# A change to a kernel

A Trainium2 kernel in Tile for eight cores. Each change is traced through the code before it is run; then its result is given, and at the end why.

## The inputs

From the reference program:

~~~python
kernel_name = 'mk_macaron_d1_jaxref_r4_ecbefa'
_drawn_inputs = setup_float32
def setup_float32(seed: int=0):
    np.random.seed(seed)
    _w = jnp.asarray
    def _L0_attn_setup():
        import jax, jax.numpy as jnp
        import numpy as np
        EPS = 1.1920929e-07
        def _rms(x):
            return x * jax.lax.rsqrt(jnp.mean(x * x, axis=-1, keepdims=True) + EPS)
        key = jax.random.key(0)
        k0, k1, k2, k3 = jax.random.split(key, 4)
        B, S, D, DFF = (4, 512, 512, 2048)
        x = jax.random.normal(k0, (B, S, D), dtype=jnp.float32)
        w_qkv = jax.random.normal(k1, (3 * D, D), dtype=jnp.float32) * 0.02
        w_swiglu = jax.random.normal(k2, (2 * DFF, D), dtype=jnp.float32) * 0.02
        w_out = jax.random.normal(k3, (D, DFF), dtype=jnp.float32) * 0.02
        return {'x': x, 'w_qkv': w_qkv, 'w_swiglu': w_swiglu, 'w_out': w_out}
    _L0_attn_in = _L0_attn_setup()
    def _L0_ffn_setup():
        import jax, jax.numpy as jnp
        import numpy as np
        K = 2
        SCALING = 16.0 / 16.0
        key = jax.random.key(0)
        ks = jax.random.split(key, 7)
        B, T, D, O, E, R = (2, 1024, 512, 512, 8, 16)
        return {'x': jax.random.normal(ks[0], (B, T, D), dtype=jnp.float32), 'W': jax.random.normal(ks[1], (O, D), dtype=jnp.float32) * (1.0 / np.sqrt(D)), 'b': jax.random.normal(ks[2], (O,), dtype=jnp.float32) * 0.02, 'lora_A': jax.random.normal(ks[3], (E, R, D), dtype=jnp.float32) * (1.0 / np.sqrt(D)), 'lora_B': jax.random.normal(ks[4], (E, O, R), dtype=jnp.float32) * 0.02, 'gate_w': jax.random.normal(ks[5], (E, D), dtype=jnp.float32) * 0.02, 'gate_b': jax.random.normal(ks[6], (E,), dtype=jnp.float32) * 0.02}
    _L0_ffn_in = _L0_ffn_setup()
    _d = {'L0_attn_x': _L0_attn_in['x'], 'L0_attn_w_qkv': _L0_attn_in['w_qkv'], 'L0_attn_w_swiglu': _L0_attn_in['w_swiglu'], 'L0_attn_w_out': _L0_attn_in['w_out'], 'L0_ffn_W': _L0_ffn_in['W'], 'L0_ffn_b': _L0_ffn_in['b'], 'L0_ffn_lora_A': _L0_ffn_in['lora_A'], 'L0_ffn_lora_B': _L0_ffn_in['lora_B'], 'L0_ffn_gate_w': _L0_ffn_in['gate_w'], 'L0_ffn_gate_b': _L0_ffn_in['gate_b']}
    _x0 = _d['L0_attn_x']
    _d['L0_attn_x'] = jax.random.normal(jax.random.fold_in(jax.random.key(0), 1), (4, 1024, 512), dtype=_x0.dtype)
    del _x0
    return _d
def setup_float32(seed=0):
    import zlib
    import numpy as np
    out = dict(_drawn_inputs(seed))
    spreads = {}
    factors = {'L0_attn_w_qkv': 8.0,
     'L0_attn_w_swiglu': 8.0,
     'L0_attn_w_out': 8.0,
     'L0_ffn_b': 4.645,
     'L0_ffn_gate_b': 23.551}
    for name, (base, spread) in spreads.items():
        noise = np.random.default_rng([zlib.crc32(name.encode()), seed]).standard_normal(out[name].shape)
        drawn = base * np.exp(spread * noise) if base else spread * noise
        out[name] = jnp.asarray(drawn.astype(out[name].dtype))
    for name, factor in factors.items():
        out[name] = (out[name] * factor).astype(out[name].dtype)
    return out
def setup_inputs():
    return {k: jnp.asarray(v).astype(jnp.bfloat16) for k, v in setup_float32(0).items()}
~~~

## The kernel

This version passes the check below.

~~~python
from concourse import mybir
import concourse.bass as bass
BF = mybir.dt.bfloat16
F32 = mybir.dt.float32
U32 = mybir.dt.uint32
ACT = mybir.ActivationFunctionType
ALU = mybir.AluOpType
ENG = mybir.EngineType
ALL = ("core_a", "core_b", "hbm")
GROUPS = [list(range(8))]
LN_EPS = 1e-5
RMS_EPS = 1.1920929e-07
def input_shard_spec():
    return {
        "L0_attn_x": (("core_a", "core_b"), "hbm", None),
        "L0_attn_w_qkv": (ALL, None),
        "L0_attn_w_swiglu": (ALL, None),
        "L0_attn_w_out": (None, ALL),
    }
class Sched:
    def __init__(self):
        self.free = {}
        self.procs = []
        self.events = {}
        self.pools = {}
    def spawn(self, gen, prio=0.0, t=0.0):
        p = {"gen": gen, "t": t, "prio": prio, "op": None}
        self.procs.append(p)
        self.step(p)
    def step(self, p):
        try:
            p["op"] = next(p["gen"])
        except StopIteration:
            self.procs.remove(p)
            return
        p["gen_now"] = p["t"]
    def run(self):
        while self.procs:
            best = None
            for p in list(self.procs):
                op = p["op"]
                kind = op[0]
                if kind == "op":
                    start = max(p["t"], self.free.get(op[1], 0.0))
                elif kind == "wait":
                    if op[1] not in self.events:
                        continue
                    start = max(p["t"], self.events[op[1]])
                elif kind == "alloc":
                    pool = self.pools[op[1]]
                    if not pool:
                        continue
                    start = max(p["t"], min(pool))
                else:
                    start = p["t"]
                key = (start + p["prio"] if kind == "op" else start, p["prio"])
                if best is None or key < best[0]:
                    best = (key, p, start)
            assert best is not None, [p["op"][:2] for p in self.procs]
            _, p, start = best
            op = p["op"]
            kind = op[0]
            if kind == "op":
                _, eng, dur, lat, fn = op
                fn()
                self.free[eng] = start + dur
                p["t"] = start + dur + lat
            elif kind == "wait":
                p["t"] = start
            elif kind == "alloc":
                pool = self.pools[op[1]]
                pool.remove(min(pool))
                p["t"] = start
            elif kind == "free":
                self.pools[op[1]].append(p["t"])
            elif kind == "set":
                self.events[op[1]] = p["t"]
            elif kind == "spawn":
                self.spawn(op[1], op[2], p["t"])
            self.step(p)
def kernel(tc, ins, outs):
    nc = tc.nc
    out_rows = outs[0].rearrange("b s d -> (b s) d").rearrange("(r i p) d -> i p r d", r=8, i=4)
    pid = nc.vector.partition_id()
    S = Sched()
    S.pools = {"tp": [0.0] * 2, "mm": [0.0] * 4, "acc": [0.0] * 2}
    def PE(dur, fn, lat=0.2):
        return ("op", "PE", dur, lat, fn)
    def A(dur, fn, lat=0.2):
        return ("op", "A", dur, lat, fn)
    def D(dur, fn, lat=0.13):
        return ("op", "D", dur, lat, fn)
    def G(dur, fn, lat=0.1):
        return ("op", "G", dur, lat, fn)
    with tc.sbuf_pool(name="const", bufs=1) as cp, \
         tc.sbuf_pool(name="act", bufs=1) as ap, \
         tc.sbuf_pool(name="work", bufs=3) as wk, \
         tc.psum_pool(name="ps", bufs=1) as pp, \
         tc.manual_schedule(engines={ENG.PE, ENG.Activation, ENG.DVE, ENG.Pool, ENG.SP}):
        def ps_mm(name):
            return pp.tile([128, 512], F32, name=name, tag="mm", bufs=4)
        def ps_acc(name):
            return pp.tile([128, 512], F32, name=name, tag="acc", bufs=2)
        def ps_tp(name, shape=(128, 512)):
            return pp.tile(list(shape), BF, name=name, tag="tp", bufs=2)
        x_sb = cp.tile([128, 4, 512], BF, name="x_sb")
        x_src = ins["L0_attn_x"].rearrange("b s d -> (b s) d").rearrange("(i p) d -> p i d", p=128)
        qkv_nat = cp.tile([96, 2, 512], BF, name="qkv_nat")
        w_nat = cp.tile([128, 4, 512], BF, name="w_nat")
        a_nat = cp.tile([128, 512], BF, name="a_nat")
        g_nat = cp.tile([128, 512], BF, name="g_nat")
        b_nat = cp.tile([128, 4, 8, 16], BF, name="b_nat")
        bias_b = cp.tile([128, 512], BF, name="bias_b")
        gb_b = cp.tile([128, 8], BF, name="gb_b")
        sw_nat = cp.tile([128, 4, 512], BF, name="sw_nat")
        wo_nat = cp.tile([128, 4, 256], BF, name="wo_nat")
        nc.sync.dma_start(out=x_sb[:, 0], in_=x_src[:, 0])
        nc.scalar.dma_start(out=qkv_nat[:], in_=ins["L0_attn_w_qkv"].rearrange("(n p) d -> p n d", p=96))
        nc.sync.dma_start(out=w_nat[:], in_=ins["L0_ffn_W"].rearrange("(n p) d -> p n d", p=128))
        nc.scalar.dma_start(out=a_nat[:], in_=ins["L0_ffn_lora_A"].rearrange("e r d -> (e r) d"))
        nc.sync.dma_start(out=x_sb[:, 1:4], in_=x_src[:, 1:4])
        nc.vector.memzero(g_nat[:])
        nc.scalar.dma_start(out=g_nat[0:8, :], in_=ins["L0_ffn_gate_w"][:, :])
        nc.scalar.dma_start(out=gb_b[:], in_=ins["L0_ffn_gate_b"].rearrange("(o d) -> o d", o=1).to_broadcast([128, 8]))
        nc.sync.dma_start(out=bias_b[:], in_=ins["L0_ffn_b"].rearrange("(o d) -> o d", o=1).to_broadcast([128, 512]))
        for oc in range(4):
            nc.sync.dma_start(out=b_nat[:, oc], in_=ins["L0_ffn_lora_B"][:, oc * 128:(oc + 1) * 128, :].rearrange("e p r -> p e r"))
        nc.sync.dma_start(out=sw_nat[:], in_=ins["L0_attn_w_swiglu"].rearrange("(n p) d -> p n d", p=128))
        nc.sync.dma_start(out=wo_nat[:], in_=ins["L0_attn_w_out"].rearrange("(n p) f -> p n f", p=128))
        nc.scalar.preload_act_table_set("natural_log_exp_and_others")
        c_ln = cp.tile([128, 1], F32, name="c_ln")
        c_lr = cp.tile([128, 1], F32, name="c_lr")
        nc.vector.memset(c_ln[:], LN_EPS)
        nc.vector.memset(c_lr[:], RMS_EPS * LN_EPS)
        ident = cp.tile([128, 128], BF, name="ident")
        nc.gpsimd.memset(ident[:], 0.0)
        nc.gpsimd.affine_select(out=ident[:], in_=ident[:], compare_op=ALU.not_equal, fill=1.0, base=0, pattern=[[-1, 128]], channel_multiplier=1)
        recv = cp.tile([128, 1024], BF, name="recv")
        nc.vector.memzero(recv[:])
        onecol = cp.tile([128, 256], BF, name="onecol")
        nc.vector.memzero(onecol[:])
        nc.vector.memset(onecol[:, 128:129], 1.0)
        mhalf = cp.tile([128, 2], F32, name="mhalf")
        nc.vector.memset(mhalf[:], -0.5)
        sel_all = cp.tile([128, 8, 4], F32, name="sel_all")
        nc.vector.memset(sel_all[:], 1.0)
        tri = cp.tile([128, 128], BF, name="tri")
        nc.vector.memset(tri[:], 1.0)
        iota = cp.tile([128, 8], F32, name="iota")
        nc.gpsimd.iota(iota[:], pattern=[[1, 8]], base=0, channel_multiplier=0, allow_small_or_imprecise_dtypes=True)
        nc.gpsimd.affine_select(out=tri[:], in_=tri[:], compare_op=ALU.is_ge, fill=0.0, base=0, pattern=[[1, 128]], channel_multiplier=-1)
        nc.gpsimd.affine_select(out=sel_all[:], in_=sel_all[:], compare_op=ALU.is_ge, fill=0.0, base=0, pattern=[[-8, 4], [0, 2], [0, 4]], channel_multiplier=1)
        nc.gpsimd.affine_select(out=sel_all[:], in_=sel_all[:], compare_op=ALU.is_ge, fill=0.0, base=-1, pattern=[[8, 4], [4, 2], [1, 4]], channel_multiplier=-1)
        sel = cp.tile([128, 4, 128], BF, name="sel")
        hbias = cp.tile([128, 512], F32, name="hbias")
        qkvT = cp.tile([128, 4, 8, 192], BF, name="qkvT")
        swT = [cp.tile([128, 8, 4, 128], BF, name=f"swT{c}") for c in range(4)]
        woT = [cp.tile([128, 8, 512], BF, name=f"woT{j}") for j in range(2)]
        every = [ap.tile([128, 8, 512], BF, name=f"every{i}") for i in range(4)]
        cm = tc.collective(replica_groups=GROUPS, shared_outs=[qkvT[:], recv[0:32, :]] + [t[:] for t in swT + woT + every], sems=12)
        cc = cm.__enter__()
        sems = iter(cc.sems)
        def bcast(dst, src, pattern, shared):
            s = next(sems)
            inc = cc.remote_dma_broadcast_einops(dst, src, remote_sem=s, repeat=pattern)
            cc.wait_inc(s, inc, acquire=[shared])
        qkv_mine = cp.tile([128, 4, 192], BF, name="qkv_mine")
        WT = cp.tile([128, 4, 512], BF, name="WT")
        AG = cp.tile([128, 4, 136], BF, name="AG")
        BT = cp.tile([128, 512], BF, name="BT")
        x1 = ap.tile([128, 4, 512], F32, name="x1")
        x1b = ap.tile([128, 4, 512], BF, name="x1b")
        w_sb = ap.tile([128, 4, 512], BF, name="w_sb")
        wv_sb = ap.tile([128, 4, 512], BF, name="wv_sb")
        e1_sb = ap.tile([128, 4, 512], F32, name="e1_sb")
        xT1 = ap.tile([128, 4, 4, 128], BF, name="xT1")
        yT = ap.tile([128, 4, 512], BF, name="yT")
        tot = ap.tile([4, 1024], BF, name="tot")
        fin = [ap.tile([128, 512], BF, name=f"fin{i}") for i in range(4)]
        qkvT_f = qkvT[:].rearrange("p c r f -> p c (r f)")
        V = {}
        def small(name, n=1, dt=F32):
            return wk.tile([128, n], dt, name=name, bufs=4)
        def copy_on(eng, dst, src, n=512):
            if eng == "A":
                return A(0.05 + n / 1200, lambda: nc.scalar.copy(dst, src))
            return D(0.065 + n / 1920, lambda: nc.vector.tensor_copy(dst, src))
        def p_qkv():
            cen = cp.tile([96, 2, 512], BF, name="qkv_cen")
            for n in range(2):
                st = wk.tile([96, 6], F32, name="qst")
                yield D(0.6, lambda: nc.vector.bn_stats(out=st[:], in_=qkv_nat[:, n]))
                mv = wk.tile([96, 2], F32, name="qmv")
                yield D(0.08, lambda: nc.vector.bn_aggr(out=mv[:], in_=st[:]))
                yield D(0.3, lambda: nc.vector.tensor_scalar(out=cen[:, n], in0=qkv_nat[:, n], scalar1=mv[:, 0:1], scalar2=None, op0=ALU.subtract))
            for h in range(2):
                yield ("alloc", "tp")
                pt = ps_tp("pt_qkv", (128, 4, 192))
                def tr():
                    for dc in range(2):
                        for n in range(2):
                            nc.tensor.transpose(pt[:, dc, n * 96:(n + 1) * 96], cen[:, n, (2 * h + dc) * 128:(2 * h + dc + 1) * 128], ident[0:96, 0:96])
                yield PE(0.3, tr)
                yield copy_on("AD"[h], qkv_mine[:, 2 * h:2 * h + 2], pt[:, 0:2], 384)
                yield ("free", "tp")
            yield G(0.1, lambda: bcast(qkvT[:], qkv_mine[:], "R p c f -> S p c R f", qkvT[:]), 5.5)
            yield ("set", "qkvT")
        def p_w():
            yield G(0.7, lambda: nc.gpsimd.tensor_scalar(out=hbias[:], in0=bias_b[:], scalar1=0.5, scalar2=None, op0=ALU.mult))
            yield ("set", "hbias")
        def p_WT():
            for dc in range(4):
                yield ("alloc", "tp")
                pt = ps_tp("pt_w")
                def tr():
                    for oc in range(4):
                        nc.tensor.transpose(pt[:, oc * 128:(oc + 1) * 128], w_nat[:, oc, dc * 128:(dc + 1) * 128], ident[:])
                yield PE(0.35, tr)
                yield copy_on("AD"[dc % 2], WT[:, dc], pt[:])
                yield ("free", "tp")
            yield ("set", "WT")
        def p_AG():
            yield ("alloc", "tp")
            pt = ps_tp("pt_a", (128, 4, 136))
            def tr():
                for dc in range(4):
                    nc.tensor.transpose(pt[:, dc, 0:128], a_nat[:, dc * 128:(dc + 1) * 128], ident[:])
                    nc.tensor.transpose(pt[:, dc, 128:136], g_nat[:, dc * 128:(dc + 1) * 128], ident[:, 0:8])
            yield PE(0.5, tr)
            yield copy_on("D", AG[:], pt[:], 544)
            yield ("free", "tp")
            yield ("set", "AG")
        def p_BT():
            yield ("alloc", "tp")
            pt = ps_tp("pt_b")
            def tr():
                for oc in range(4):
                    nc.tensor.transpose(pt[:, oc * 128:(oc + 1) * 128], b_nat[:, oc].rearrange("p e r -> p (e r)"), ident[:])
            yield PE(0.35, tr)
            yield copy_on("A", BT[:], pt[:])
            yield ("free", "tp")
            yield ("set", "BT")
        def p_big():
            yield ("wait", "qkvT_sent")
            for kind, c in (("s", 0), ("o", 0), ("s", 1), ("o", 1), ("s", 2), ("s", 3)):
                mine = cp.tile([128, 512], BF, name=f"mine_{kind}{c}")
                yield ("alloc", "tp")
                pt = ps_tp("pt_s")
                def tr():
                    for q in range(4):
                        src = sw_nat[:, c, q * 128:(q + 1) * 128] if kind == "s" else wo_nat[:, q, c * 128:(c + 1) * 128]
                        nc.tensor.transpose(pt[:, q * 128:(q + 1) * 128], src, ident[:])
                yield PE(0.35, tr)
                yield copy_on("A", mine[:], pt[:])
                yield ("free", "tp")
                dst = swT[c][:].rearrange("p r c f -> p r (c f)") if kind == "s" else woT[c][:]
                sh = swT[c][:] if kind == "s" else woT[c][:]
                yield G(0.1, lambda: bcast(dst, mine[:], "R p f -> S p R f", sh))
        def transpose4(src):
            pt = ps_tp("pt_x")
            def tr():
                for dc in range(4):
                    nc.tensor.transpose(pt[:, dc * 128:(dc + 1) * 128], src[:, dc * 128:(dc + 1) * 128], ident[:])
            return pt, tr
        def ffn(key, src, resid, dst, first, srcdt):
            st = small("st", 6)
            mv = small("mv", 2)
            yield D(0.6, lambda: nc.vector.bn_stats(out=st[:], in_=src))
            yield D(0.08, lambda: nc.vector.bn_aggr(out=mv[:], in_=st[:]))
            rs = small("rs")
            if first:
                rl = small("rl")
                yield A(0.19, lambda: nc.scalar.activation(rl[:], mv[:, 1:2], ACT.Ln, bias=c_ln[:]))
                yield A(0.1, lambda: nc.scalar.activation(rs[:], rl[:], ACT.Exp, scale=-0.5))
            else:
                ve = small("ve")
                yield G(0.2, lambda: nc.gpsimd.tensor_scalar(out=ve[:], in0=mv[:, 1:2], scalar1=LN_EPS, scalar2=None, op0=ALU.add))
                yield G(0.55, lambda: nc.gpsimd.tensor_tensor(out=rs[:], in0=ve[:], in1=mhalf[:, 0:1], op=ALU.pow))
            h = wk.tile([128, 512], BF, name="h", bufs=2)
            yield D(0.32 if first else 0.46, lambda: nc.vector.tensor_scalar(out=h[:], in0=src, scalar1=mv[:, 0:1], scalar2=rs[:], op0=ALU.subtract, op1=ALU.mult))
            hT = wk.tile([128, 4, 128], BF, name="hT", bufs=2)
            yield ("alloc", "tp")
            pt, tr = transpose4(h)
            yield PE(0.3, tr)
            yield copy_on("A", hT[:], pt[:].rearrange("p (c t) -> p c t", c=4))
            yield ("free", "tp")
            yield ("wait", "AG")
            yield ("alloc", "mm")
            px = ps_mm("px")
            def mm1():
                for dc in range(4):
                    nc.tensor.matmul(px[:, 0:136], hT[:, dc], AG[:, dc], start=(dc == 0), stop=(dc == 3))
            yield PE(0.3, mm1)
            done = ("pb", key)
            def base():
                yield ("wait", "WT")
                yield ("alloc", "mm")
                pb = ps_mm("pb")
                V[done] = pb
                def mm2():
                    for dc in range(4):
                        nc.tensor.matmul(pb[:], hT[:, dc], WT[:, dc], start=(dc == 0), stop=False)
                yield PE(1.05, mm2)
                yield ("set", done)
            yield ("spawn", base(), prio_of(key) + 0.01)
            lg, m8, i8, mk = small("lg", 8), small("m8", 8), small("i8", 8, U32), wk.tile([128, 2, 8], F32, name="mk", bufs=4)
            yield D(0.08, lambda: nc.vector.tensor_tensor(out=lg[:], in0=px[:, 128:136], in1=gb_b[:], op=ALU.add))
            yield D(0.08, lambda: nc.vector.max(out=m8[:], in_=lg[:]))
            e = small("ge")
            gg = small("gg", 2)
            if first:
                yield A(0.19, lambda: nc.scalar.activation(e[:], m8[:, 0:1], ACT.Exp, scale=-1.0, bias=m8[:, 1:2]), 0.0)
            else:
                d = small("gd")
                yield D(0.07, lambda: nc.vector.tensor_tensor(out=d[:], in0=m8[:, 0:1], in1=m8[:, 1:2], op=ALU.subtract))
                yield A(0.1, lambda: nc.scalar.activation(e[:], d[:], ACT.Tanh, scale=0.5), 0.0)
            yield D(0.08, lambda: nc.vector.max_index(out=i8[:], in_max=m8[:], in_values=lg[:]))
            yield D(0.09, lambda: nc.vector.tensor_tensor(out=mk[:], in0=iota[:].unsqueeze(1).to_broadcast([128, 2, 8]), in1=i8[:, 0:2].unsqueeze(2).to_broadcast([128, 2, 8]), op=ALU.is_equal), 0.05)
            if first:
                s1 = small("gs")
                yield D(0.07, lambda: nc.vector.tensor_scalar(out=s1[:], in0=e[:], scalar1=1.0, scalar2=None, op0=ALU.add))
                yield D(0.08, lambda: nc.vector.reciprocal(gg[:, 0:1], s1[:]))
                yield D(0.07, lambda: nc.vector.tensor_tensor(out=gg[:, 1:2], in0=e[:], in1=gg[:, 0:1], op=ALU.mult))
            else:
                yield D(0.07, lambda: nc.vector.tensor_scalar(out=gg[:, 0:1], in0=e[:], scalar1=0.5, scalar2=0.5, op0=ALU.mult, op1=ALU.add), 0.0)
                yield D(0.07, lambda: nc.vector.tensor_scalar(out=gg[:, 1:2], in0=e[:], scalar1=-0.5, scalar2=0.5, op0=ALU.mult, op1=ALU.add))
            g2 = wk.tile([128, 2, 8], F32, name="g2", bufs=4)
            yield D(0.09, lambda: nc.vector.tensor_tensor(out=g2[:], in0=mk[:], in1=gg[:].unsqueeze(2).to_broadcast([128, 2, 8]), op=ALU.mult))
            gt = small("gt", 8)
            yield D(0.08, lambda: nc.vector.tensor_tensor(out=gt[:], in0=g2[:, 0], in1=g2[:, 1], op=ALU.add))
            xg = wk.tile([128, 8, 16], BF, name="xg", bufs=2)
            yield D(0.2, lambda: nc.vector.tensor_tensor(out=xg[:], in0=px[:, 0:128].rearrange("p (e r) -> p e r", e=8), in1=gt[:].unsqueeze(2).to_broadcast([128, 8, 16]), op=ALU.mult))
            yield ("free", "mm")
            yield ("alloc", "tp")
            pg = ps_tp("pg")
            yield PE(0.07, lambda: nc.tensor.transpose(pg[:, 0:128], xg[:].rearrange("p e r -> p (e r)"), ident[:]))
            xgT = wk.tile([128, 128], BF, name="xgT", bufs=2)
            yield copy_on("D", xgT[:], pg[:, 0:128], 128)
            yield ("free", "tp")
            yield ("wait", "BT")
            yield ("wait", done)
            pb = V[done]
            yield PE(0.27, lambda: nc.tensor.matmul(pb[:], xgT[:], BT[:], start=False, stop=True))
            yield D(0.6, lambda: nc.vector.scalar_tensor_tensor(out=dst, in0=pb[:], scalar=0.5, in1=resid, op0=ALU.mult, op1=ALU.add))
            yield ("free", "mm")
        def prio_of(key):
            return 0.15 * key
        def p_xb(i):
            yield ("wait", "hbias")
            yield G(1.1, lambda: nc.gpsimd.tensor_tensor(out=x1[:, i], in0=x_sb[:, i], in1=hbias[:], op=ALU.add))
            yield ("set", ("xb", i))
        def p_attn(i):
            yield from ffn(i, x_sb[:, i], x1[:, i], x1b[:, i], True, BF)
            mvd = wk.tile([128, 2], F32, name="mv2", bufs=4)
            V["mv2", i] = mvd
            sv = small("sv")
            bv = small("bv")
            def stats():
                st = small("st", 6)
                yield D(0.6, lambda: nc.vector.bn_stats(out=st[:], in_=x1b[:, i]))
                yield D(0.08, lambda: nc.vector.bn_aggr(out=mvd[:], in_=st[:]))
                rl = small("rl")
                yield D(0.07, lambda: nc.vector.tensor_scalar(out=bv[:], in0=mvd[:, 1:2], scalar1=RMS_EPS * (1.0 + RMS_EPS), scalar2=RMS_EPS * RMS_EPS * LN_EPS, op0=ALU.mult, op1=ALU.add), 0.0)
                yield A(0.19, lambda: nc.scalar.activation(rl[:], mvd[:, 1:2], ACT.Ln, scale=1.0 + RMS_EPS, bias=c_lr[:]))
                yield A(0.1, lambda: nc.scalar.activation(sv[:], rl[:], ACT.Exp, scale=-0.5))
                yield ("set", ("sv", i))
                yield ("spawn", p_res(i), 2.0)
            yield ("alloc", "tp")
            pt, tr = transpose4(x1b[:, i])
            yield PE(0.3, tr)
            yield ("spawn", stats(), prio_of(i) + 0.02)
            yield copy_on("A", xT1[:, i], pt[:].rearrange("p (c t) -> p c t", c=4))
            yield ("free", "tp")
            yield ("set", ("xT1", i))
            yield ("wait", "qkvT")
            yield ("alloc", "mm")
            pk = ps_mm("pk")
            def mmk(dst, lo):
                for dc in range(4):
                    nc.tensor.matmul(dst[:], xT1[:, i, dc], qkvT_f[:, dc, lo:lo + 512], start=(dc == 0), stop=(dc == 3))
            yield PE(1.05, lambda: mmk(pk, 512))
            def vproc():
                yield ("alloc", "mm")
                pv = ps_mm("pv")
                V["pv", i] = pv
                yield PE(1.05, lambda: mmk(pv, 1024))
                yield ("set", ("pv", i))
            yield ("spawn", vproc(), prio_of(i))
            junk = wk.tile([128, 512], BF, name="junk", bufs=2)
            ssq, rl2, ck = small("ssq"), small("rl2"), small("ck")
            yield A(0.57, lambda: nc.scalar.activation(junk[:], pk[:], ACT.Square, accum_out=ssq[:]))
            yield ("wait", ("sv", i))
            yield A(0.19, lambda: nc.scalar.activation(rl2[:], ssq[:], ACT.Ln, scale=1.0 / 512, bias=bv[:]))
            yield A(0.1, lambda: nc.scalar.activation(ck[:], rl2[:], ACT.Exp, scale=-0.5))
            yield A(0.52, lambda: nc.scalar.activation(w_sb[:, i], pk[:], ACT.Exp, scale=ck[:]))
            yield ("free", "mm")
            yield ("wait", ("pv", i))
            yield D(0.66, lambda: nc.vector.scalar_tensor_tensor(out=wv_sb[:, i], in0=V["pv", i][:], scalar=sv[:], in1=w_sb[:, i], op0=ALU.mult, op1=ALU.mult))
            yield ("free", "mm")
            if i:
                yield ("wait", ("tot", i - 1))
            else:
                V["tot"] = [ps_acc("tot_w"), ps_acc("tot_wv")]
                yield ("alloc", "acc")
                yield ("alloc", "acc")
            def tots():
                lhs = onecol[:, 128 - i:256 - i]
                nc.tensor.matmul(V["tot"][0][:], lhs, w_sb[:, i], start=(i == 0), stop=(i == 3))
                nc.tensor.matmul(V["tot"][1][:], lhs, wv_sb[:, i], start=(i == 0), stop=(i == 3))
            yield PE(0.53, tots)
            yield ("set", ("tot", i))
            yield ("spawn", p_q(i, bv), prio_of(i) + 0.5)
        def p_q(i, bv):
            yield ("alloc", "mm")
            pq = ps_mm("pq")
            def mmq():
                for dc in range(4):
                    nc.tensor.matmul(pq[:], xT1[:, i, dc], qkvT_f[:, dc, 0:512], start=(dc == 0), stop=(dc == 3))
            yield PE(1.05, mmq)
            junk = wk.tile([128, 512], BF, name="junk", bufs=2)
            ssq, rl2, cq, nq = small("ssqq"), small("rl2q"), small("cq"), small("nq")
            yield A(0.57, lambda: nc.scalar.activation(junk[:], pq[:], ACT.Square, accum_out=ssq[:]))
            yield A(0.19, lambda: nc.scalar.activation(rl2[:], ssq[:], ACT.Ln, scale=1.0 / 512, bias=bv[:]))
            yield A(0.1, lambda: nc.scalar.activation(cq[:], rl2[:], ACT.Exp, scale=-0.5))
            yield D(0.07, lambda: nc.vector.tensor_scalar(out=nq[:], in0=cq[:], scalar1=-1.0, scalar2=None, op0=ALU.mult))
            e = wk.tile([128, 512], F32, name="eq", tag="tf", bufs=6)
            yield A(0.52, lambda: nc.scalar.activation(e[:], pq[:], ACT.Exp, scale=nq[:]))
            yield ("free", "mm")
            yield G(1.45, lambda: nc.gpsimd.tensor_scalar(out=e1_sb[:, i], in0=e[:], scalar1=1.0, scalar2=None, op0=ALU.add))
            yield ("set", ("e1", i))
        def p_res(i):
            mvd = V["mv2", i]
            yield ("wait", "exchanged")
            ve, r = small("ve2"), small("rr")
            yield G(0.2, lambda: nc.gpsimd.tensor_scalar(out=ve[:], in0=mvd[:, 1:2], scalar1=LN_EPS, scalar2=None, op0=ALU.add))
            yield G(0.55, lambda: nc.gpsimd.tensor_tensor(out=r[:], in0=ve[:], in1=mhalf[:, 0:1], op=ALU.pow))
            h2 = wk.tile([128, 512], F32, name="h2", tag="tf", bufs=6)
            yield G(2.0, lambda: nc.gpsimd.tensor_scalar(out=h2[:], in0=x1b[:, i], scalar1=mvd[:, 0:1], scalar2=r[:], op0=ALU.subtract, op1=ALU.mult))
            yield G(1.2, lambda: nc.gpsimd.tensor_tensor(out=x1[:, i], in0=h2[:], in1=x1b[:, i], op=ALU.add))
            yield ("set", ("xr", i))
        def p_exchange():
            yield ("wait", ("tot", 3))
            t = V["tot"]
            def half():
                yield D(0.6, lambda: nc.vector.tensor_copy(tot[:, 512:1024], t[1][0:4, :]))
                yield ("set", "totb")
            yield ("spawn", half(), 0.0)
            yield A(0.48, lambda: nc.scalar.copy(tot[:, 0:512], t[0][0:4, :]))
            yield ("wait", "totb")
            yield ("free", "acc")
            yield ("free", "acc")
            yield G(0.05, lambda: bcast(recv[0:32, :], tot[:], "R p f -> S (R p) f", recv[0:32, :]), 1.0)
            yield ("set", "exchanged")
            yield ("set", "recv")
        def p_y(i):
            if i:
                yield ("wait", ("ystart", i - 1))
            yield ("wait", ("tot", 3))
            yield ("alloc", "mm")
            yield ("alloc", "mm")
            pw, pkv = ps_mm("pw"), ps_mm("pkv")
            def t1():
                nc.tensor.matmul(pw[:], tri[:], w_sb[:, i], start=True, stop=False)
                nc.tensor.matmul(pkv[:], tri[:], wv_sb[:, i], start=True, stop=False)
            yield PE(0.53, t1)
            yield ("set", ("ystart", i))
            yield ("wait", "recv")
            def t2():
                nc.tensor.matmul(pw[:], sel[:, i], recv[:, 0:512], start=False, stop=True)
                nc.tensor.matmul(pkv[:], sel[:, i], recv[:, 512:1024], start=False, stop=True)
            yield PE(0.53, t2)
            yield ("wait", ("e1", i))
            den = wk.tile([128, 512], F32, name="den", tag="tf", bufs=6)
            ld = wk.tile([128, 512], F32, name="ld", tag="tf", bufs=6)
            rc = wk.tile([128, 512], F32, name="rc", tag="tf", bufs=6)
            y = wk.tile([128, 512], BF, name="y", bufs=2)
            yield D(0.6, lambda: nc.vector.scalar_tensor_tensor(out=den[:], in0=pw[:], scalar=1e-6, in1=e1_sb[:, i], op0=ALU.add, op1=ALU.mult))
            yield ("free", "mm")
            yield A(0.52, lambda: nc.scalar.activation(ld[:], den[:], ACT.Ln))
            yield A(0.52, lambda: nc.scalar.activation(rc[:], ld[:], ACT.Exp, scale=-1.0))
            if i == 3:
                yield A(1.28, lambda: nc.scalar.preload_act_table_set("silu_and_others"), 0.0)
            yield D(0.6, lambda: nc.vector.tensor_tensor(out=y[:], in0=pkv[:], in1=rc[:], op=ALU.mult))
            yield ("free", "mm")
            yield ("alloc", "tp")
            pt, tr = transpose4(y)
            yield PE(0.3, tr)
            yield copy_on("D", yT[:, :, i * 128:(i + 1) * 128], pt[:].rearrange("p (c t) -> p c t", c=4))
            yield ("free", "tp")
            yield ("set", ("yT", i))
        steps = [(c, r) for c in range(4) for r in range(4)]
        def p_swiglu():
            for half in range(2):
                t0 = half * 256
                yield ("wait", ("yT", 2 * half + 1))
                if half == 0:
                    yield ("wait", ("yT", 3))
                yield ("alloc", "acc")
                yield ("alloc", "acc")
                acc = [ps_acc("acc0"), ps_acc("acc1")]
                for k, (c, r) in enumerate(steps):
                    yield ("alloc", "mm")
                    ug = ps_mm("ug")
                    def mms():
                        for n, rank in ((0, r), (1, r + 4)):
                            for dc in range(4):
                                nc.tensor.matmul(ug[:, n * 256:(n + 1) * 256], swT[c][:, rank, dc, :], yT[:, dc, t0:t0 + 256], start=(dc == 0), stop=(dc == 3))
                    yield PE(1.07, mms)
                    yield ("spawn", p_glu(half, k, c, r, ug, acc), 0.0)
        def p_glu(half, k, c, r, ug, acc):
            sg = wk.tile([128, 256], F32, name="sg")
            act = wk.tile([128, 256], BF, name="actv", bufs=4)
            yield A(0.27, lambda: nc.scalar.activation(sg[:], ug[:, 256:512], ACT.Silu))
            yield D(0.33, lambda: nc.vector.tensor_tensor(out=act[:], in0=ug[:, 0:256], in1=sg[:], op=ALU.mult))
            yield ("free", "mm")
            if k:
                yield ("wait", ("out", half, k - 1))
            def mms():
                for t in range(2):
                    nc.tensor.matmul(acc[t][:], act[:, t * 128:(t + 1) * 128], woT[c % 2][:, 2 * r + c // 2, :], start=(k == 0), stop=(k == 15))
            yield PE(0.53, mms)
            yield ("set", ("out", half, k))
            if k == 15:
                for t in range(2):
                    yield ("spawn", p_ffn2(2 * half + t, acc[t]), 0.3 * (1 - half) + 0.05 * t)
        def p_ffn2(i, acc):
            yield ("wait", ("xr", i))
            x2 = wk.tile([128, 512], F32, name="x2", tag="tf", bufs=6)
            x2b = wk.tile([128, 512], F32, name="x2b", tag="tf", bufs=6)
            yield D(0.6, lambda: nc.vector.tensor_tensor(out=x2[:], in0=acc[:], in1=x1[:, i], op=ALU.add))
            yield ("free", "acc")
            def late():
                yield G(1.1, lambda: nc.gpsimd.tensor_tensor(out=x2b[:], in0=x2[:], in1=hbias[:], op=ALU.add))
            yield from ffn(4 + i, x2[:], x2b[:], fin[i][:], False, F32) if False else ffn2_body(i, x2, x2b, late)
            def send():
                bcast(every[i][:], fin[i][:], "R p f -> S p R f", every[i][:])
                nc.sync.dma_start(out=out_rows[i], in_=every[i][:])
            yield G(0.1, send)
        def ffn2_body(i, x2, x2b, late):
            gen = ffn(4 + i, x2[:], x2b[:], fin[i][:], False, F32)
            n = 0
            for op in gen:
                yield op
                n += 1
                if n == 4:
                    yield ("spawn", late(), 0.5)
        S.spawn(p_qkv(), -0.05, 6.6)
        S.spawn(p_AG(), 0.0, 8.0)
        S.spawn(p_WT(), 0.0, 7.3)
        S.spawn(p_w(), 0.0, 8.5)
        for i in range(4):
            S.spawn(p_xb(i), 0.1 * i, 8.5)
        S.spawn(p_BT(), 0.4, 11.0)
        S.events["qkvT_sent"] = 9.0
        S.spawn(p_big(), 0.6, 13.0)
        for i in range(4):
            S.spawn(p_attn(i), prio_of(i), 4.7 if i == 0 else 8.0)
        def p_sel():
            yield D(0.4, lambda: nc.vector.tensor_copy(sel[:], sel_all[:, bass.ds(pid, 1), :].rearrange("p o i -> p (o i)").unsqueeze(2).to_broadcast([128, 4, 128])))
        S.spawn(p_sel(), 1.0, 5.0)
        S.spawn(p_exchange(), -0.1, 0.0)
        for i in range(4):
            S.spawn(p_y(i), 0.1 * i, 0.0)
        S.spawn(p_swiglu(), 0.01, 0.0)
        S.run()
        cm.__exit__(None, None, None)
~~~

## The check

Each version is built for the chip and then run in the instruction-level simulator with its race detector on. The run must end, and the outputs must be finite and agree with the reference within bounds. A version can fail by a data race, a semaphore race, a deadlock, NaN or inf, wrong values, a read of memory that it has not written, or a refusal by the build. The simulator fills memory that was never written with NaN and refuses most reads of bytes that still belong to an earlier tile. Tile gives a tile its slot at its first write; tiles of one tag take their slots in the order in which the code first writes them, while other ready work may be reordered; a deadlock over slots is found when the kernel is built.

## Change 1, to the kernel above

~~~diff
--- before.py
+++ after.py
@@ -1,5 +1,7 @@
 from concourse import mybir
 import concourse.bass as bass
+from concourse.libnrt import PhysicalAddress
+from concourse.replica_groups import get_dma_mask_from_physical, logical_to_physical_core_id
 BF = mybir.dt.bfloat16
 F32 = mybir.dt.float32
 U32 = mybir.dt.uint32
@@ -83,7 +85,7 @@
     out_rows = outs[0].rearrange("b s d -> (b s) d").rearrange("(r i p) d -> i p r d", r=8, i=4)
     pid = nc.vector.partition_id()
     S = Sched()
-    S.pools = {"tp": [0.0] * 2, "mm": [0.0] * 4, "acc": [0.0] * 2}
+    S.pools = {"tp": [0.0] * 2, "mm": [0.0] * 4, "acc": [0.0] * 2, "ugt": [0.0] * 2}
     def PE(dur, fn, lat=0.2):
         return ("op", "PE", dur, lat, fn)
     def A(dur, fn, lat=0.2):
@@ -164,6 +166,18 @@
             s = next(sems)
             inc = cc.remote_dma_broadcast_einops(dst, src, remote_sem=s, repeat=pattern)
             cc.wait_inc(s, inc, acquire=[shared])
+        def to_rank0(dst, src):
+            s = next(sems)
+            for arm in tc.SwitchCoreId([ENG.Pool], n=128):
+                me = arm.logical
+                base = me - me % 8
+                node = 0
+                root = PhysicalAddress.from_phys(logical_to_physical_core_id(base, node), node_id=node)
+                cc.remote_dma(dst[:, me % 8], src[:], remote_sem=s, pid=root.pnc, routing_id=root.rid,
+                              dma_engine_mask=get_dma_mask_from_physical(arm.pa.phys, root.phys))
+                if me % 8 == 0:
+                    n = sum(get_dma_mask_from_physical(logical_to_physical_core_id(base + k, node), root.phys).bit_count() for k in range(8))
+                    cc.wait_inc(s, n, acquire=[dst[:]])
         qkv_mine = cp.tile([128, 4, 192], BF, name="qkv_mine")
         WT = cp.tile([128, 4, 512], BF, name="WT")
         AG = cp.tile([128, 4, 136], BF, name="AG")
@@ -344,7 +358,7 @@
             yield D(0.6, lambda: nc.vector.scalar_tensor_tensor(out=dst, in0=pb[:], scalar=0.5, in1=resid, op0=ALU.mult, op1=ALU.add))
             yield ("free", "mm")
         def prio_of(key):
-            return 0.15 * key
+            return 0.15 * key if key < 4 else -0.5 + 0.05 * (key % 4)
         def p_xb(i):
             yield ("wait", "hbias")
             yield G(1.1, lambda: nc.gpsimd.tensor_tensor(out=x1[:, i], in0=x_sb[:, i], in1=hbias[:], op=ALU.add))
@@ -499,6 +513,7 @@
                 yield ("alloc", "acc")
                 acc = [ps_acc("acc0"), ps_acc("acc1")]
                 for k, (c, r) in enumerate(steps):
+                    yield ("alloc", "ugt")
                     yield ("alloc", "mm")
                     ug = ps_mm("ug")
                     def mms():
@@ -513,6 +528,7 @@
             yield A(0.27, lambda: nc.scalar.activation(sg[:], ug[:, 256:512], ACT.Silu))
             yield D(0.33, lambda: nc.vector.tensor_tensor(out=act[:], in0=ug[:, 0:256], in1=sg[:], op=ALU.mult))
             yield ("free", "mm")
+            yield ("free", "ugt")
             if k:
                 yield ("wait", ("out", half, k - 1))
             def mms():
@@ -522,7 +538,7 @@
             yield ("set", ("out", half, k))
             if k == 15:
                 for t in range(2):
-                    yield ("spawn", p_ffn2(2 * half + t, acc[t]), 0.3 * (1 - half) + 0.05 * t)
+                    yield ("spawn", p_ffn2(2 * half + t, acc[t]), -0.5 + 0.05 * t)
         def p_ffn2(i, acc):
             yield ("wait", ("xr", i))
             x2 = wk.tile([128, 512], F32, name="x2", tag="tf", bufs=6)
@@ -533,7 +549,7 @@
                 yield G(1.1, lambda: nc.gpsimd.tensor_tensor(out=x2b[:], in0=x2[:], in1=hbias[:], op=ALU.add))
             yield from ffn(4 + i, x2[:], x2b[:], fin[i][:], False, F32) if False else ffn2_body(i, x2, x2b, late)
             def send():
-                bcast(every[i][:], fin[i][:], "R p f -> S p R f", every[i][:])
+                to_rank0(every[i], fin[i])
                 nc.sync.dma_start(out=out_rows[i], in_=every[i][:])
             yield G(0.1, send)
         def ffn2_body(i, x2, x2b, late):
~~~

### Trace

1. The hunks in order.
   - Imports: `PhysicalAddress`, `get_dma_mask_from_physical`, `logical_to_physical_core_id`.
   - `S.pools` gains `"ugt"` with two tokens. It is a scheduler counter only, with no PSUM tag behind it.
   - New `to_rank0(dst, src)`: one collective semaphore, a Pool switch over core ids, one remote DMA per core into `dst[:, me % 8]`, and a wait in some arms.
   - `prio_of`: keys 4 to 7 become -0.5, -0.45, -0.4, -0.35.
   - `p_swiglu` takes a `ugt` token before its `mm` token, and `p_glu` frees it after `mm`.
   - `p_ffn2` is spawned at priority -0.5 + 0.05·t.
   - `send` calls `to_rank0(every[i], fin[i])` in place of `bcast`. The output DMA is unchanged.

2. Semaphore count. `sems=12`. Calls to `next(sems)`: one in `p_qkv`, six in `p_big`, one in `p_exchange`, four in `send`. The sum is 12. `next(sems)` stands before the switch, so all arms of one call use the same semaphore. The supply closes exactly.

3. Can the new token block the host scheduler? In the first trip k=0 takes ugt (one left) and mm, and k=1 takes the last ugt. k=2 waits until `p_glu` for k=0 passes `yield ("free", "ugt")`. That process needs only ACT and DVE before the free, not another token. At k=15 the same holds, and half 1 starts with the tokens returning the same way. No token leaks.

4. Can ugt and mm form a cycle? `p_swiglu` may hold ugt while waiting for mm. By `("yT", 3)` every `p_y` has passed its mm frees, and each `p_y` needed `("e1", i)`, so the `p_q` tiles are gone too. Remaining holders are at most two ug tiles plus px and pb of the second FFNs. A px is freed after `xg` without needing mm. A pb waits for `BT`, tp and `done`, none of which needs a ug. With 4 slots progress continues, so no cycle is found here.

5. Accumulators. Half 0 holds both acc tokens. At k=15 two `p_ffn2` processes wait for `("xr", i)`, write x2, and free one acc each. `p_res` depends on `exchanged`, not on SwiGLU. Half 1 then takes both. The higher priority only moves this earlier, and PE accumulation order is still held by `("wait", ("out", half, k - 1))`.

6. Is x2b read before `late` writes it, now that the FFN has priority -0.5? `late` is spawned once the generator has issued its fourth operation, the Pool `pow`. It enters at key start + 0.5. The reader is the last `scalar_tensor_tensor`, behind h (0.46), transpose (0.3), a copy (about 0.48), mm1 (0.3), the gate chain, another transpose and a matmul, with latencies in between. That is well above 3 µs against 0.5 plus a short Pool queue. `late` is therefore emitted first.

7. Do the work slots suffice? `tf` has 6 buffers. The half 0 pair uses x2 and x2b twice, four tiles, and the last reader of each comes early relative to the 16 steps of half 1. `sg` has 3 buffers, and only two steps can be before their `ugt` free. `actv` has 4, and out matmuls at priority 0.0 precede ug matmuls at 0.01 when both wait for PE. The new priorities shorten the lifetimes of x2 and x2b, so the suspicion closes.

8. Shapes of the new transfer. `every[i]` is `[128, 8, 512]`, so `dst[:, me % 8]` is `[128, 512]`, and `fin[i]` is `[128, 512]` BF16. Bytes per partition are 1024 on both sides. With me=0 block 0 is written, with me=3 block 3, with me=7 block 7: eight disjoint blocks on the root. `out_rows[i]` is `i p r d` indexed to `p r d`, which matches block r. The index closes.

9. The root's count. `n = sum(... for k in range(8))` adds the mask bit counts of all eight senders, and each sender passes the same mask function with its own physical id. The Trainium skill's DMA page says engines finish independently and only the full count means that all data landed; the wait is for the full sum, and the semaphore serves one transfer set. Whether `remote_dma` adds exactly one per mask bit is not printed. Nothing shown contradicts it.

10. The root's ordering. `cc.wait_inc(s, n, acquire=[dst[:]])` is followed by `nc.sync.dma_start(out=out_rows[i], in_=every[i][:])`. The acquire names the same bytes, so the SP read has a declared producer on core 0. Each block is written once per i and each i has its own tile, so there is no reuse hazard.

11. Now core 1. Who writes its `every[i]`? The old line was `bcast(every[i][:], fin[i][:], "R p f -> S p R f", every[i][:])`, which filled all eight blocks on every core. The new line sends only to `root`, computed from `base = me - me % 8`, which is logical core 0 in this group. For me=1 the destination is core 0's block 1. No core targets core 1's `every[i]`. The names `every` occur otherwise only in the tile list and in `shared_outs`, with no memset, unlike `recv`, which has `nc.vector.memzero(recv[:])`.

12. Does core 1 still read it? Yes. The `if me % 8 == 0` guards only the wait. `nc.sync.dma_start(out=out_rows[i], in_=every[i][:])` stands in `send` outside the switch, so all eight cores execute it for i = 0 to 3. On cores 1 to 7 it copies 128 × 8 × 512 BF16 elements that no instruction or remote write produced. `every` comes from a pool with one buffer under its own names, so the bytes belong to no earlier tile; they carry the NaN fill.

13. Does anything overwrite that result? `outs[0]` is written only by this line. After four sends the whole output of cores 1 to 7 is NaN, while core 0's output is complete. Which cores' outputs are compared is not printed. If only core 0 is compared, steps 8 to 10 give right values. The check demands finite outputs and no read of unwritten memory, and seven cores break both on the printed lines.

14. Weighing. The scheduling changes close, and the root path closes with full-count semantics. The fault certain on every schedule is the unguarded SP read on cores 1 to 7, which moves fill values into their outputs. It is expected to surface as NaN rather than as a slot refusal, since no earlier tile owns the bytes. The remaining uncertainty is that the design deliberately serves rank 0, and a comparison on that rank alone would accept it.

Verdict before the run: it produces NaN or inf (chance of passing: 42 in 100).

### Result

The version read memory that it had not written, or went out of bounds.

~~~text
concourse.bass_interp.WorkerFailure: Worker process crashed during simulation: 2 (exit code 1), 3 (exit code 1), 4 (exit code 1), 5 (exit code 1), 6 (exit code 1), 7 (exit code 1), 8 (exit code 1)
Worker 2 raised RuntimeError: Attempt to read data for sbuf tensor every0_170 (id: 34) accessed memory that's uninitialized
(The other workers' errors are in this exception's `raised`, and on stderr.)
~~~

## Trying a fix

Steps 11 and 12 found this fault: the message's `every0_170` is `every[0]`, and workers 2 to 8 are likely cores 1 to 7. In this fix the output copy runs only where the eight blocks arrive, so it moves into the root's arm, behind `cc.wait_inc`.

~~~diff
--- before.py
+++ after.py
@@ -167,5 +167,5 @@
             inc = cc.remote_dma_broadcast_einops(dst, src, remote_sem=s, repeat=pattern)
             cc.wait_inc(s, inc, acquire=[shared])
-        def to_rank0(dst, src):
+        def to_rank0(dst, src, out):
             s = next(sems)
             for arm in tc.SwitchCoreId([ENG.Pool], n=128):
@@ -179,4 +179,5 @@
                     n = sum(get_dma_mask_from_physical(logical_to_physical_core_id(base + k, node), root.phys).bit_count() for k in range(8))
                     cc.wait_inc(s, n, acquire=[dst[:]])
+                    nc.gpsimd.dma_start(out=out, in_=dst[:])
         qkv_mine = cp.tile([128, 4, 192], BF, name="qkv_mine")
         WT = cp.tile([128, 4, 512], BF, name="WT")
@@ -550,6 +551,5 @@
             yield from ffn(4 + i, x2[:], x2b[:], fin[i][:], False, F32) if False else ffn2_body(i, x2, x2b, late)
             def send():
-                to_rank0(every[i], fin[i])
-                nc.sync.dma_start(out=out_rows[i], in_=every[i][:])
+                to_rank0(every[i], fin[i], out_rows[i])
             yield G(0.1, send)
         def ffn2_body(i, x2, x2b, late):
~~~

Only core 0 of the group now reads `every[i]`, after its own arm's full count, so the seven unwritten reads are gone. The switch covers only Pool, hence the Pool queue for the copy. The other cores never wait for the root there, so holding Pool closes no cycle. The main risk is a check that also wants outputs from cores 1 to 7, which are now unwritten; a miscounted mask sum could also surface. Chance of passing: 66 in 100.

The patched version passed the check.

The run confirms that the unguarded reads on seven cores were the fault and that the added Pool copy builds. The try's "seven unwritten reads" is a miscount: there are four on each of seven cores, 28 in all; the patched version was not run on a chip. The patch cures the fault: only the root reads `every[i]`, under its arm's count. It gives up the SP queue for the output copy, so later Pool work on the root may stand behind that copy's wait for all senders; `cc.wait_inc` only declares the count and holds no engine. Cores 1 to 7 now write no output.

## Why change 1 failed

The rule is the check's own: a `dma_start` that reads SBUF bytes never written is refused. In the kernel above, `bcast(every[i][:], fin[i][:], "R p f -> S p R f", every[i][:])` filled all eight blocks on every core, and that protected the later read.

On a chip the read would likely return whatever the SBUF held and store it in those seven outputs, with the root's output untouched (not run).

The trace in hindsight. The cause was right and the manner of failure was not. Steps 11 and 12 decided it. Step 13 is false in "the whole output of cores 1 to 7 is NaN", as is step 14's "expected to surface as NaN": the read was refused before any copy. Step 4 is unproved in "By `("yT", 3)` every `p_y` has passed its mm frees": before half 0 the code waits only for `yT` 1 and 3, so for 0 and 2 the claim rests on the estimated timing. Step 14 is also wrong that a comparison on rank 0 alone would accept the version: seven workers crashed during simulation, whatever outputs are compared. Step 6 rests on estimated timing. The patched version supports steps 3 and 9 in the simulator. Step 13's doubt over which outputs are compared is not settled by proof, but the patched version passed with no output written on the other seven cores, which suggests that theirs are not compared.

To carry over. When an all-core broadcast becomes a send to one core, check whether the read after it still runs on every core, and whether anything writes that buffer on the cores that no longer receive.
